# A change to a kernel

A Trainium2 kernel in raw Bass. Each change is traced through the code before it is run; then its result is given, and at the end why.

## The inputs

From the reference program:

~~~python
kernel_name = 'mk_dlrm_tower_d1_rec_r8_8b07ad'
~~~

The reference program's inputs, by name, type and shape:

~~~text
dense_ctx: float32 [2048, 16]
ids: int32 [2048, 39]
tbl_0: float32 [12500, 16]
tbl_1: float32 [1250, 16]
tbl_2: float32 [125000, 16]
tbl_3: float32 [1000, 16]
tbl_4: float32 [125000, 16]
tbl_5: float32 [12500, 16]
tbl_6: float32 [12500, 16]
tbl_7: float32 [1250, 16]
tbl_8: float32 [1250, 16]
tbl_9: float32 [1000, 16]
tbl_10: float32 [1000, 16]
tbl_11: float32 [1000, 16]
tbl_12: float32 [1000, 16]
tbl_13: float32 [1250, 16]
tbl_14: float32 [1250, 16]
tbl_15: float32 [1000, 16]
tbl_16: float32 [125000, 16]
tbl_17: float32 [12500, 16]
tbl_18: float32 [1250, 16]
tbl_19: float32 [1250, 16]
tbl_20: float32 [12500, 16]
tbl_21: float32 [125000, 16]
tbl_22: float32 [125000, 16]
tbl_23: float32 [1000, 16]
tbl_24: float32 [1250, 16]
tbl_25: float32 [1000, 16]
tbl_26: float32 [1000, 16]
tbl_27: float32 [1000, 16]
tbl_28: float32 [1000, 16]
tbl_29: float32 [12500, 16]
tbl_30: float32 [12500, 16]
tbl_31: float32 [1000, 16]
tbl_32: float32 [1000, 16]
tbl_33: float32 [12500, 16]
tbl_34: float32 [125000, 16]
tbl_35: float32 [125000, 16]
tbl_36: float32 [1250, 16]
tbl_37: float32 [1000, 16]
tbl_38: float32 [125000, 16]
W_top1: float32 [272, 512]
b_top1: float32 [512]
W_top2: float32 [512, 256]
b_top2: float32 [256]
W_top3: float32 [256, 1]
L0_rec_w0: float32 [39, 39, 128]
L0_rec_w1: float32 [39, 64, 128]
L0_rec_w2: float32 [39, 64, 128]
L0_rec_b0: float32 [128]
L0_rec_b1: float32 [128]
L0_rec_b2: float32 [128]
~~~

## The kernel

This version passes the check below.

~~~python
import concourse.bass as bass
from concourse import mybir
from contextlib import ExitStack
F32 = mybir.dt.float32
I32 = mybir.dt.int32
F32R = mybir.dt.float32r
ALU = mybir.AluOpType
ACT = mybir.ActivationFunctionType
AXIS = mybir.AxisListType
B, F, D, P = 2048, 39, 16, 128
S = 128
HALF = S // 2
GROUPS = B // P
CHUNKS = 4
CB = P // CHUNKS
N = CB * D
DIAG = 3
T0 = 7
R0 = DIAG * F
R0_LAST = 2 * F
TX = 20
WRAP = 20
COLS = B * D
QUAD = 4
RING = 4
SL0, SLX = -(-T0 // QUAD), TX // QUAD
SLC = SL0 + 2 * SLX
L0_FIRST = range(0, T0, QUAD)
FIRST_TILE = (0, 4, 16, 8, 12)
V, G = "VectorE", "GpSimd"
SPLITS = {0: [(0, 0, 4, V)],
          1: [(0, 0, 2, G), (1, 0, 2, G), (2, 0, 2, V), (2, 3, 1, V), (3, 0, 2, V), (4, 0, 2, V)],
          2: [(0, 0, 2, G), (1, 0, 2, G), (2, 0, 2, G), (2, 3, 1, G), (3, 0, 2, G), (3, 2, 2, G),
              (4, 0, 2, G)]}
EARLY = {1: 5, 2: 4}
SPLITS_C = sum(len(SPLITS[n]) for n in SPLITS)
def lows(n, engine):
    return sum(who == engine for _, _, _, who in SPLITS[n])
LOWS_C = {who: sum(lows(n, who) for n in SPLITS) for who in (V, G)}
COPIES_C = lows(1, V)
assert lows(0, G) == lows(2, V) == 0
GATHERS_AHEAD = 20
GATHERS_AT = [range(20, 30), range(30, F), range(0, 10), range(10, 20)]
PARTS = 6
PLACES, tile = {}, 0
for n in (1, 0, 2):
    PLACES[n] = []
    for _, _, m, _ in SPLITS[n]:
        if tile % PARTS + m > PARTS:
            tile = 0
        PLACES[n].append(tile % PARTS)
        tile += m if m > 1 else 0
assert all(place + m <= PARTS for n in SPLITS for (_, _, m, _), place in zip(SPLITS[n], PLACES[n]))
SPLIT_TILES = {n: [(FIRST_TILE if n else L0_FIRST)[k] + at + i
                   for k, at, m, _ in SPLITS[n] for i in range(m) if m > 1] for n in SPLITS}
PLAIN_TILES = {n: [t for t in range(TX - 1 if n else T0) if t not in SPLIT_TILES[n]] for n in SPLITS}
W_ORDER = (1, 2, 0)
W_SPLITS = {n: len(SPLIT_TILES[n]) + (n > 0) for n in SPLITS}
X0_DIAG_DMAS, X0_PAIRS_DMAS, ST_DMAS = 2 * DIAG, 3, 4
RAW_DMAS, WEIGHT_DMAS, TOP_DMAS = 2, 3, 10
H1, H2, DENSE = 512, 256, 16
DENSE_ROWS = 2 * 32 + DENSE
BT2, WT3 = 3 + H1 // P, 3 + (H1 + H2) // P
COLUMNS = WT3 + H2 // P
NB = 512
assert CB < NB < B and len(SPLITS[0]) == 1
def top_order():
    steps = []
    for n in range(B // NB + 1):
        if n < B // NB:
            steps += [("h1", n, m) for m in range(H1 // P)]
        if n > 0:
            steps += [("h2", n - 1, m) for m in range(H2 // P)] + [("y", n - 1, 0)]
    return steps
TOP_ORDER = top_order()
TOP_STEPS = len(TOP_ORDER)
def last_h1(n):
    return TOP_ORDER.index(("h1", n, H1 // P - 1)) + 1
def build(nc, tables, ids, dense_t, w0f, w0s, w1, w2, small, wt1, wt1c, wt2, out):
    xt = nc.dram_tensor("x0_transposed", [F + WRAP, COLS], F32, kind="Internal").ap()
    sums = nc.dram_tensor("sums", [2, P, B], F32, kind="Internal").ap()
    ctx = ExitStack()
    with ctx:
        def sb(name, shape, dt=F32):
            return ctx.enter_context(nc.sbuf_tensor(name, shape, dt))
        def ps(name):
            return ctx.enter_context(nc.psum_tensor(name, [P, N], F32))
        def sem(name):
            return ctx.enter_context(nc.semaphore(name))
        x0_pairs = [sb(f"x0_pairs{i}", [P, TX, N]) for i in range(2)]
        x0_diag = sb("x0_diag", [P, T0 + 1, N])
        prod = sb("prod", [P, RING, QUAD, N])
        hi_parts = sb("hi_parts", [P, PARTS, N], F32R)
        lo_parts = sb("lo_parts", [P, PARTS, N], F32R)
        half_parts = sb("half_parts", [P, N], F32R)
        logit01 = sb("logit01", [P, NB])
        logit2 = sb("logit2", [P, NB])
        idx = sb("idx", [P, F], I32)
        emb = sb("emb", [P, F * D])
        stage = sb("stage", [P, CHUNKS, D // 2, CB])
        ident = sb("ident", [P, P])
        w_plain = [sb(f"w{n}_plain", [P, len(PLAIN_TILES[n]), S]) for n in SPLITS]
        w_hi = [sb(f"w{n}_hi", [P, W_SPLITS[n], S], F32R) for n in SPLITS]
        w_lo = [sb(f"w{n}_lo", [P, W_SPLITS[n], S], F32R) for n in SPLITS]
        columns = sb("columns", [P, COLUMNS])
        b0_sb, b1_sb, b2_sb = (columns[:, i:i + 1] for i in range(3))
        bt1_sb, bt2_sb, wt3_sb = (columns[:, i:j] for i, j in ((3, BT2), (BT2, WT3), (WT3, COLUMNS)))
        def early_part(first, tiles):
            return x0_pairs[1][:, first:first + 4, :].rearrange("p a n -> p (a n)")[:, 0:tiles * S]
        w0_raw, w0_swapped = early_part(0, T0)[0:R0], early_part(4, T0)[0:R0]
        w_raw = [w0_raw[:, 0:W_SPLITS[0] * S], early_part(8, W_SPLITS[1]), early_part(12, W_SPLITS[2])]
        def top_part(first, n):
            return x0_pairs[0][:, first:first + n, :].rearrange("p a n -> p (a n)")
        wt1a_sb, wt1b_sb, wt1c_sb = top_part(0, 1), top_part(1, 1), top_part(2, 1)[0:DENSE_ROWS]
        wt2_sb = top_part(3, 2).rearrange("p (t n) -> p t n", n=H2)
        dense_sb = top_part(5, 4)[0:DENSE_ROWS]
        h2_sb = top_part(9, 4).rearrange("p (i m n) -> p i m n", i=2, n=NB)
        y_sb = top_part(5, 4)[96:97]
        early01, early2 = top_part(17, 3), top_part(13, 3)
        window01, window2 = logit01[:, NB - P:], logit2[:, NB - P:]
        h1_sb = x0_diag[:].rearrange("p (i m) n -> p i m n", i=2)
        dense_parts = hi_parts[0:DENSE_ROWS, 0:B // N].rearrange("p t n -> p (t n)")
        wt1c_parts = half_parts[0:DENSE_ROWS]
        z = [ps("z0"), ps("z1"), ps("z2")]
        hi_copy = ctx.enter_context(nc.psum_tensor("hi_copy", [P, 2, N], F32))
        turned = [hi_copy[:, 0, :], hi_copy[:, 1, :]]
        direct01 = ps("direct01")
        xk1, xk2 = ps("xk1"), ps("xk2")
        xk0 = xk2
        top = [z[0], z[1], direct01, xk1, xk2, z[2]]
        swapped_in = sem("swapped_in")
        raw_in = sem("raw_in")
        w0_summed = sem("w0_summed")
        w_hi_ready = sem("w_hi_ready")
        w_split = sem("w_split")
        weights_in = sem("weights_in")
        top_weights_in = sem("top_weights_in")
        ident_zero = sem("ident_zero")
        ident_ready = sem("ident_ready")
        first_idx_in = sem("first_idx_in")
        idx_in = sem("idx_in")
        waits_held = sem("waits_held")
        gathered = sem("gathered")
        turned_ready = sem("turned_ready")
        stage_ready = sem("stage_ready")
        xt_stored = sem("xt_stored")
        x0_diag_in = sem("x0_diag_in")
        x0_pairs_in = [sem(f"x0_pairs_in{i}") for i in range(2)]
        prod_ready = sem("prod_ready")
        hi_ready = sem("hi_ready")
        hi_copied = sem("hi_copied")
        xk0_ready = sem("xk0_ready")
        lo_ready = {V: sem("lo_vector_ready"), G: sem("lo_gpsimd_ready")}
        slot_free = sem("slot_free")
        xk_ready = [sem("xk1_ready"), sem("xk2_ready")]
        direct01_ready = sem("direct01_ready")
        direct2_ready = sem("direct2_ready")
        summed01 = sem("summed01")
        summed2 = sem("summed2")
        windows_zero = sem("windows_zero")
        window01_stored = sem("window01_stored")
        window2_stored = sem("window2_stored")
        h_ready = sem("h_ready")
        h_relu = sem("h_relu")
        top_hi_ready = sem("top_hi_ready")
        top_lo_ready = sem("top_lo_ready")
        y_stored = sem("y_stored")
        def low_part(engine, layer, pos, at, m, place, copy, done):
            held, rows = prod[:, pos % RING], P if layer else R0
            if m == 1:
                hi = direct01[0:HALF] if copy else half_parts[0:HALF].bitcast(F32)
                engine.tensor_tensor(half_parts[0:HALF], held[0:HALF, at, :], hi,
                                     ALU.subtract).then_inc(done, 1)
            else:
                hi = (hi_copy[0:rows, 0:m, :] if copy else
                      hi_parts[0:rows, place:place + m, :].bitcast(F32))
                engine.tensor_tensor(lo_parts[0:rows, place:place + m, :], held[0:rows, at:at + m, :],
                                     hi, ALU.subtract).then_inc(done, 1)
        def diag_band(engine, chunk, i):
            rows = slice(i * F, (i + 1) * F)
            shifted = bass.AP(tensor=chunk.tensor, offset=chunk[i:i + F].offset,
                              ap=[[COLS, F], [DIAG * COLS, T0], [1, N]])
            engine.dma_start(x0_diag[rows, 0:T0, :], shifted).then_inc(x0_diag_in, 16)
            engine.dma_start(x0_diag[rows, T0, :], chunk[0:F]).then_inc(x0_diag_in, 16)
        def pairs_half(engine, chunk, c, half):
            src = chunk[half:half + F - 1].rearrange("(t two) n -> t two n", two=2)[:, 0, :]
            engine.dma_start(x0_pairs[c % 2][half * HALF:(half + 1) * HALF, 0:TX - 1, :],
                             src.partition_broadcast(HALF)).then_inc(x0_pairs_in[c % 2], 16)
        block = ctx.enter_context(nc.Block())
        @block.sync
        def _(sp):
            sp.dma_start(idx[:], ids[0:P, :]).then_inc(first_idx_in, 16)
            sp.dma_start(w0_swapped, w0s).then_inc(swapped_in, 16)
            sp.dma_start(w0_raw, w0f).then_inc(swapped_in, 16)
            plain = [len(PLAIN_TILES[n]) for n in (1, 2)]
            for raw, w, first in zip(w_raw[1:], (w1, w2), plain):
                sp.dma_start(raw.rearrange("p (t s) -> p t s", s=S), w[:, first:]).then_inc(raw_in, 16)
            loads = [(w_plain[1][:], w1[:, 0:plain[0]]), (w_plain[2][:], w2[:, 0:plain[1]]),
                     (columns[:], small)]
            assert len(loads) == WEIGHT_DMAS
            for dst, src in loads:
                sp.dma_start(dst, src).then_inc(weights_in, 16)
            sums_done = sp.alloc_register("sums_done")
            slots_done = sp.alloc_register("slots_done")
            def ahead(value):
                return value if isinstance(value, int) else sp.snap(value)
            def store_group(bt):
                first = ahead(bt * (P * D))
                sp.wait_ge(stage_ready, 2 * (bt + 1))
                cols = xt[:, bass.ds(first, P * D)].rearrange(
                    "f (c e n) -> f c e n", c=CHUNKS, e=2)
                for half in range(2):
                    src = stage[half:2 * F:2].rearrange("p c d b -> p c (d b)")
                    sp.dma_start(cols[0:F, :, half, :], src).then_inc(xt_stored, 16)
                    sp.dma_start(cols[F:F + WRAP, :, half, :], src[0:WRAP]).then_inc(xt_stored, 16)
            def load_chunk(bt, c):
                first = ahead(bt * (P * D) + c * N)
                sums = bt * CHUNKS + c
                slots = sums * SLC - SLC + SL0 + 1
                if not isinstance(bt, int):
                    sp.reg_mov(sums_done, sums)
                    sp.reg_mov(slots_done, slots)
                    sums, slots = sums_done, slots_done
                if c == 0:
                    sp.wait_ge(xt_stored, 16 * ST_DMAS * (bt + 1))
                if not (isinstance(bt, int) and bt == c == 0):
                    sp.wait_ge(summed2, sums)
                chunk = xt[:, bass.ds(first, N)]
                for i in range(DIAG - 1):
                    diag_band(sp, chunk, i)
                if isinstance(bt, int) and bt == c == 0:
                    sp.wait_ge(x0_diag_in, 16 * X0_DIAG_DMAS)
                else:
                    sp.wait_ge(prod_ready, slots)
                pairs_half(sp, chunk, c, 0)
                src = chunk[F - 1:F].rearrange("o n -> (o n)")
                sp.dma_start(x0_pairs[c % 2][:, TX - 1, :], src.partition_broadcast(P)
                             ).then_inc(x0_pairs_in[c % 2], 16)
            def store_window(which, bt):
                window, stored = ((window01, window01_stored), (window2, window2_stored))[which]
                cols = sums[which, :, bass.ds(ahead(bt * P), P)]
                sp.dma_start(cols, window).then_inc(stored, 16)
            def load_top():
                sp.wait_ge(prod_ready, (GROUPS * CHUNKS - 1) * SLC + SL0 + 1)
                sp.wait_ge(window01_stored, 16 * GROUPS)
                sp.wait_ge(window2_stored, 16 * GROUPS)
                loads = [
                    (wt1a_sb[0:HALF], wt1[HALF:P]), (wt1a_sb[HALF:P], wt1[0:HALF]),
                    (wt1b_sb, wt1[P:2 * P]), (wt1c_sb, wt1c),
                    (wt2_sb, wt2.rearrange("(t p) n -> p t n", p=P)), (dense_sb, dense_t),
                    (early01, sums[0, :, P:P + B - NB]), (early2, sums[1, :, P:P + B - NB]),
                    (logit01[:, 0:NB - P], sums[0, :, P + B - NB:]),
                    (logit2[:, 0:NB - P], sums[1, :, P + B - NB:]),
                ]
                assert len(loads) == TOP_DMAS
                for dst, src in loads:
                    sp.dma_start(dst, src).then_inc(top_weights_in, 16)
            store_group(0)
            sp.wait_ge(w0_summed, 2)
            sp.wait_ge(w_split, 3)
            load_chunk(0, 0)
            def group(bt, last):
                for c in range(CHUNKS):
                    if c == 0:
                        sp.wait_ge(summed01, bt * CHUNKS + 1)
                        store_window(0, bt)
                    if c == 1:
                        sp.wait_ge(summed2, bt * CHUNKS + 2)
                        store_window(1, bt)
                    if c == 2 and not last:
                        store_group(bt + 1)
                    if c < CHUNKS - 1:
                        load_chunk(bt, c + 1)
                    elif not last:
                        load_chunk(bt + 1, 0)
                    else:
                        load_top()
            sp.wait_ge(windows_zero, 1)
            with sp.Fori(0, GROUPS - 1) as bt:
                group(bt, False)
            group(GROUPS - 1, True)
            sp.wait_ge(h_relu, TOP_STEPS)
            sp.dma_start(out, y_sb).then_inc(y_stored, 16)
            sp.wait_ge(y_stored, 16)
        @block.gpsimd
        def _(pool):
            nc.gpsimd.memset(ident[:], 0.0).then_inc(ident_zero, 1)
            pool.wait_ge(ident_zero, 1)
            nc.gpsimd.affine_select(out=ident[:], in_=ident[:], compare_op=ALU.not_equal, fill=1.0,
                                    base=0, pattern=[[-1, P]], channel_multiplier=1
                                    ).then_inc(ident_ready, 1)
            def load_indices(bt):
                pool.dma_start(idx[:], ids[bass.ds(bt * P, P), :]).then_inc(idx_in, 16)
            def start_group(bt, first):
                if first:
                    pool.wait_ge(first_idx_in, 16)
                else:
                    pool.wait_ge(idx_in, 16 * bt)
                    pool.wait_ge(turned_ready, 2 * bt)
                    pool.sem_inc(waits_held, 1)
            def gather(fields):
                for f in fields:
                    nc.gpsimd.indirect_dma_start(
                        out=emb[:, f * D:(f + 1) * D], out_offset=None, in_=tables[f],
                        in_offset=bass.IndirectOffsetOnAxis(ap=idx[:, f:f + 1], axis=0),
                    ).then_inc(gathered, 16)
            def lows_of(n, chunk, done, split, pos):
                for i, (k, at, m, who) in enumerate(SPLITS[n]):
                    if who == G:
                        pool.wait_ge(hi_ready, split + i + 1)
                        if done > 0:
                            pool.wait_ge(lo_ready[G], chunk * LOWS_C[G] + done)
                        low_part(nc.gpsimd, n, pos + k, at, m, PLACES[n][i], False, lo_ready[G])
                        done += 1
                return done
            def group(bt, fields_at):
                for c in range(CHUNKS):
                    chunk = bt * CHUNKS + c
                    split, pos = len(SPLITS[0]) + chunk * SPLITS_C, SL0 + c * SLC
                    done = lows_of(1, chunk, 0, split, pos)
                    if c == 2 and len(fields_at[c]):
                        start_group(bt + 2, False)
                    gather(fields_at[c])
                    split, pos = split + len(SPLITS[1]), pos + SLX
                    if not (isinstance(bt, int) and bt == GROUPS - 1 and c == CHUNKS - 1):
                        split, pos = split + len(SPLITS[0]), pos + SL0
                    lows_of(2, chunk, done, split, pos)
                    if c == 1 and len(fields_at[2]):
                        pool.wait_ge(gathered, 16 * (bt + 2) * F)
                        pool.sem_inc(waits_held, 1)
                        load_indices(bt + 2)
            start_group(0, True)
            gather(range(F))
            pool.wait_ge(gathered, 16 * F)
            load_indices(1)
            start_group(1, False)
            gather(range(0, GATHERS_AHEAD))
            with pool.Fori(0, GROUPS - 2) as bt:
                group(bt, GATHERS_AT)
            group(GROUPS - 2, GATHERS_AT[:2] + [range(0)] * 2)
            group(GROUPS - 1, [range(0)] * CHUNKS)
        @block.vector
        def _(dve):
            dve.sem_inc(slot_free, RING)
            nc.vector.memset(window01, 0.0).then_inc(summed01, 1)
            nc.vector.memset(window2, 0.0).then_inc(windows_zero, 1)
            dve.wait_ge(swapped_in, 32)
            split = W_SPLITS[0] * S
            nc.vector.tensor_tensor(w_raw[0], w_raw[0], w0_swapped[:, 0:split], ALU.add
                                    ).then_inc(w0_summed, 1)
            nc.vector.tensor_tensor(w_plain[0][0:R0].rearrange("p t s -> p (t s)"), w0_raw[:, split:],
                                    w0_swapped[:, split:], ALU.add).then_inc(w0_summed, 1)
            for i, n in enumerate(W_ORDER):
                rows = w_raw[n].shape[0]
                dve.wait_ge(w_hi_ready, i + 1)
                nc.vector.tensor_tensor(w_lo[n][0:rows].rearrange("p t s -> p (t s)"), w_raw[n],
                                        w_hi[n][0:rows].bitcast(F32).rearrange("p t s -> p (t s)"),
                                        ALU.subtract).then_inc(w_split, 1)
            def product(slot, pos, a, xk):
                rows, n = a.shape[0], a.shape[1]
                dve.wait_ge(slot_free, slot + 1)
                nc.vector.tensor_tensor(prod[0:rows, pos % RING, 0:n, :], a,
                                        xk.unsqueeze(1).broadcast_to([rows, n, N]),
                                        ALU.mult).then_inc(prod_ready, 1)
            def subtract(late, split):
                for n, pos, copy, place, k, at, m, who in late:
                    if who == V:
                        if copy is None:
                            dve.wait_ge(hi_ready, split + 1)
                        else:
                            dve.wait_ge(hi_copied, copy + 1)
                        low_part(nc.vector, n, pos + k, at, m, place, copy is not None, lo_ready[V])
                    split += 1
                return split
            def splits_of(n, pos, slot, chunk):
                copies, here = 0, []
                for s, place in zip(SPLITS[n], PLACES[n]):
                    copy = chunk * COPIES_C + copies if n == 1 else None
                    copies += s[3] == V
                    if s[0] == slot:
                        here.append((n, pos, copy, place, *s))
                return here
            def products(n, copies, xk, slot, pos, late, split, chunk):
                first_tile, rows, tiles = (FIRST_TILE, P, TX) if n else (L0_FIRST, R0, T0)
                for k, first in enumerate(first_tile):
                    product(slot + k, pos + k, copies[0:rows, first:min(first + QUAD, tiles), :],
                            xk[0:rows])
                    split = subtract(late, split)
                    late = splits_of(n, pos, k, chunk)
                return late, split
            def sum01(bt, c):
                dve.wait_ge(direct01_ready, 2 * (bt * CHUNKS + c) + 2)
                if c == 0:
                    dve.wait_ge(window01_stored, 16 * (bt + 1))
                nc.vector.tensor_reduce(window01[:, c * CB:(c + 1) * CB],
                                        direct01[:].rearrange("p (d b) -> p b d", b=CB),
                                        AXIS.X, ALU.add).then_inc(summed01, 1)
            def sum2(bt, c):
                dve.wait_ge(direct2_ready, bt * CHUNKS + c + 1)
                if c == 1:
                    dve.wait_ge(window2_stored, 16 * (bt + 1))
                at = (c + CHUNKS - 1) % CHUNKS * CB
                nc.vector.tensor_reduce(window2[:, at:at + CB],
                                        z[2][:].rearrange("p (d b) -> p b d", b=CB),
                                        AXIS.X, ALU.add).then_inc(summed2, 1)
            dve.wait_ge(xk0_ready, 1)
            late, split = products(0, x0_diag, xk0, 0, 0, [], 0, 0)
            subtract(late, split)
            nc.vector.memset(z[2][:], 0.0).then_inc(summed2, 1)
            def group(bt, last):
                for c in range(CHUNKS):
                    chunk = bt * CHUNKS + c
                    slot, pos = SL0 + chunk * SLC, SL0 + c * SLC
                    split = len(SPLITS[0]) + chunk * SPLITS_C
                    copies = x0_pairs[c % 2]
                    dve.wait_ge(x0_pairs_in[c % 2],
                                16 * X0_PAIRS_DMAS * (bt * (CHUNKS // 2) + c // 2 + 1))
                    dve.wait_ge(xk_ready[0], chunk + 1)
                    late, split = products(1, copies, xk1, slot, pos, [], split, chunk)
                    slot, pos = slot + SLX, pos + SLX
                    if not (last and c == CHUNKS - 1):
                        dve.wait_ge(xk0_ready, chunk + 2)
                        late, split = products(0, x0_diag, xk0, slot, pos, late, split, chunk)
                        slot, pos = slot + SL0, pos + SL0
                    split = subtract(late, split)
                    sum2(bt, c)
                    dve.wait_ge(xk_ready[1], chunk + 1)
                    for k in range(SLX):
                        product(slot + k, pos + k, copies[:, FIRST_TILE[k]:FIRST_TILE[k] + QUAD, :],
                                xk2[:])
                        if k == 1:
                            sum01(bt, c)
            with dve.Fori(0, GROUPS - 1) as bt:
                group(bt, False)
            group(GROUPS - 1, True)
            dve.wait_ge(top_hi_ready, 1)
            rows = slice(DENSE_ROWS - DENSE, DENSE_ROWS)
            nc.vector.tensor_tensor(wt1c_parts[rows], wt1c_sb[rows], wt1c_parts[rows].bitcast(F32),
                                    ALU.subtract).then_inc(top_lo_ready, 1)
            for n in range(B // NB):
                if n == 1:
                    sum2(GROUPS, 0)
                dve.wait_ge(top_hi_ready, n + 2)
                rows, cols = slice(32, 64), slice(n * NB, (n + 1) * NB)
                nc.vector.tensor_tensor(dense_parts[rows, cols], dense_sb[rows, cols],
                                        dense_parts[rows, cols].bitcast(F32),
                                        ALU.subtract).then_inc(top_lo_ready, 1)
        @block.scalar
        def _(act):
            def fill_stage(bt):
                if not (isinstance(bt, int) and bt == 0):
                    act.wait_ge(xt_stored, 16 * ST_DMAS * bt)
                for q in range(2):
                    act.wait_ge(turned_ready, 2 * bt + q + 1)
                    nc.scalar.copy(stage[0:2 * F, :, 4 * q:4 * q + 4, :].rearrange("p c d b -> p d c b"),
                                   turned[q][0:2 * F, :].rearrange("p (d c b) -> p d c b", d=4, c=CHUNKS)
                                   ).then_inc(stage_ready, 1)
            def round_splits(n, some, slot, pos, used_by, chunk):
                rows = P if n else R0
                for i, ((k, at, m, who), place) in list(enumerate(zip(SPLITS[n], PLACES[n])))[some]:
                    act.wait_ge(prod_ready, slot + k + 1)
                    held = prod[0:rows, (pos + k) % RING]
                    if m == 1:
                        nc.scalar.copy(half_parts[:], held[:, at, :]).then_inc(hi_ready, 1)
                    else:
                        act.wait_ge(slot_free, RING + used_by[place + m - 1] + 1)
                        nc.scalar.copy(hi_parts[0:rows, place:place + m, :], held[:, at:at + m, :]
                                       ).then_inc(hi_ready, 1)
                        used_by.update({place + i: slot + k for i in range(m)})
                    if n == 1 and who == V:
                        copies = [s for s in SPLITS[1][0:i] if s[3] == V]
                        if m == 1:
                            nc.scalar.copy(direct01[0:HALF].bitcast(F32R), held[0:HALF, at, :]
                                           ).then_inc(hi_copied, 1)
                        else:
                            if any(s[2] == m for s in copies):
                                last = max(j for j, s in enumerate(copies) if s[2] == m)
                                act.wait_ge(lo_ready[V],
                                            len(SPLITS[0]) + chunk * LOWS_C[V] + last + 1)
                            nc.scalar.copy(hi_copy[:, 0:m, :].bitcast(F32R), held[:, at:at + m, :]
                                           ).then_inc(hi_copied, 1)
            def hand_on(layer, xk, b, slots):
                act.wait_ge(slot_free, RING + slots)
                nc.scalar.activation(xk[0:HALF], z[layer][0:HALF], ACT.Relu, bias=b[0:HALF])
                nc.scalar.activation(xk[HALF:P], z[layer][0:HALF], ACT.Relu, bias=b[0:HALF]
                                     ).then_inc(xk_ready[layer], 1)
            def chunk_columns(bt, c):
                first = bt * (P * D) + c * N
                return xt[:, bass.ds(first if isinstance(bt, int) else act.snap(first), N)]
            def load_last_band(bt, c):
                if c == 0:
                    act.wait_ge(xt_stored, 16 * ST_DMAS * (bt + 1))
                act.wait_ge(summed2, bt * CHUNKS + c)
                diag_band(nc.scalar, chunk_columns(bt, c), DIAG - 1)
            def load_second_half(bt, c):
                if c == 0:
                    act.wait_ge(xt_stored, 16 * ST_DMAS * (bt + 1))
                pairs_half(nc.scalar, chunk_columns(bt, c), c, 1)
            def copy_xk0(chunk):
                act.wait_ge(x0_diag_in, 16 * X0_DIAG_DMAS * (chunk + 1))
                nc.scalar.copy(xk0[0:R0], x0_diag[0:R0, T0, :]).then_inc(xk0_ready, 1)
            def direct_0():
                nc.scalar.activation(direct01[HALF:P], z[0][HALF:P], ACT.Relu, bias=b0_sb[HALF:P]
                                     ).then_inc(direct01_ready, 1)
            def direct_2(chunk, slots):
                act.wait_ge(slot_free, RING + slots)
                act.wait_ge(summed2, chunk + 1)
                nc.scalar.activation(z[2][:], z[2][:], ACT.Relu, bias=b2_sb
                                     ).then_inc(direct2_ready, 1)
            act.wait_ge(raw_in, 16 * RAW_DMAS)
            for n in W_ORDER:
                if n == 0:
                    act.wait_ge(w0_summed, 1)
                nc.scalar.copy(w_hi[n][0:w_raw[n].shape[0]].rearrange("p t s -> p (t s)"), w_raw[n]
                               ).then_inc(w_hi_ready, 1)
            act.wait_ge(weights_in, 16 * WEIGHT_DMAS)
            fill_stage(0)
            act.wait_ge(xt_stored, 16 * ST_DMAS)
            act.wait_ge(w0_summed, 2)
            act.wait_ge(w_split, 3)
            diag_band(nc.scalar, chunk_columns(0, 0), DIAG - 1)
            copy_xk0(0)
            pairs_half(nc.scalar, chunk_columns(0, 0), 0, 1)
            assert len(SPLITS[0]) == 1
            (k, at, m, _), = SPLITS[0]
            act.wait_ge(prod_ready, k + 1)
            nc.scalar.copy(hi_parts[0:R0, 0:m, :], prod[0:R0, k, at:at + m, :]).then_inc(hi_ready, 1)
            hand_on(0, xk1, b0_sb, SL0)
            direct_0()
            load_last_band(0, 1)
            def group(bt, last):
                before = SL0 + bt * CHUNKS * SLC
                used_by = {place + i: before - SLX + k for (k, _, m, _), place
                           in zip(SPLITS[2], PLACES[2]) if m > 1 for i in range(m)}
                for c in range(CHUNKS):
                    chunk = bt * CHUNKS + c
                    slot, pos = SL0 + chunk * SLC, SL0 + c * SLC
                    act.wait_ge(prod_ready, slot + 1)
                    if c == 2 and not last:
                        act.wait_ge(stage_ready, 2 * (bt + 2))
                    if c < CHUNKS - 1:
                        load_second_half(bt, c + 1)
                    elif not last:
                        load_second_half(bt + 1, 0)
                    round_splits(1, slice(0, EARLY[1]), slot, pos, used_by, chunk)
                    direct_2(chunk, slot)
                    if not (last and c == CHUNKS - 1):
                        copy_xk0(chunk + 1)
                    round_splits(1, slice(EARLY[1], None), slot, pos, used_by, chunk)
                    slot, pos = slot + SLX, pos + SLX
                    if not (last and c == CHUNKS - 1):
                        round_splits(0, slice(0, None), slot, pos, used_by, chunk)
                        act.wait_ge(prod_ready, slot + SL0)
                    hand_on(1, xk2, b1_sb, slot)
                    nc.scalar.activation(direct01[0:HALF], z[1][HALF:P], ACT.Relu, bias=b1_sb[HALF:P]
                                         ).then_inc(direct01_ready, 1)
                    if c + 2 < CHUNKS:
                        load_last_band(bt, c + 2)
                    elif not last:
                        load_last_band(bt + 1, c + 2 - CHUNKS)
                    if last and c == CHUNKS - 1:
                        round_splits(2, slice(0, None), slot, pos, used_by, chunk)
                    else:
                        slot, pos = slot + SL0, pos + SL0
                        round_splits(2, slice(0, EARLY[2]), slot, pos, used_by, chunk)
                        hand_on(0, xk1, b0_sb, slot)
                        act.wait_ge(summed01, chunk + 2)
                        direct_0()
                        round_splits(2, slice(EARLY[2], None), slot, pos, used_by, chunk)
                    if c == 1 and not last:
                        fill_stage(bt + 1)
            with act.Fori(0, GROUPS - 1) as bt:
                group(bt, False)
            group(GROUPS - 1, True)
            act.wait_ge(top_weights_in, 16 * TOP_DMAS)
            act.wait_ge(slot_free, RING + SLC * CHUNKS * GROUPS)
            nc.scalar.copy(wt1c_parts, wt1c_sb).then_inc(top_hi_ready, 1)
            for n in range(B // NB):
                cols = slice(n * NB, (n + 1) * NB)
                nc.scalar.copy(dense_parts[:, cols], dense_sb[:, cols]).then_inc(top_hi_ready, 1)
                if n == 0:
                    direct_2(GROUPS * CHUNKS, SLC * CHUNKS * GROUPS)
            for step, (kind, n, m) in enumerate(TOP_ORDER):
                act.wait_ge(h_ready, step + 1)
                acc = top[step % len(top)]
                if kind == "h1":
                    nc.scalar.activation(h1_sb[:, n % 2, m, :], acc[:], ACT.Relu,
                                         bias=bt1_sb[:, m:m + 1]).then_inc(h_relu, 1)
                elif kind == "h2":
                    nc.scalar.activation(h2_sb[:, n % 2, m, :], acc[:], ACT.Relu,
                                         bias=bt2_sb[:, m:m + 1]).then_inc(h_relu, 1)
                else:
                    nc.scalar.copy(y_sb[:, n * NB:(n + 1) * NB], acc[0:1, :]).then_inc(h_relu, 1)
        @block.tensor
        def _(pe):
            def transpose_group(bt):
                pe.wait_ge(gathered, 16 * F * (bt + 1))
                if not (isinstance(bt, int) and bt == 0):
                    pe.wait_ge(stage_ready, 2 * bt)
                for d in range(D // 2):
                    ins = nc.tensor.transpose(turned[d // 4][0:2 * F, d % 4 * P:(d % 4 + 1) * P],
                                              emb[:, d:F * D:D // 2], ident[:])
                    if d % 4 == 3:
                        ins.then_inc(turned_ready, 1)
            def plain_part(n, t, i, held, first, last):
                rows = P if n else R0_LAST if t + i == T0 - 1 else R0
                w = w_plain[n][0:rows, PLAIN_TILES[n].index(t + i), :]
                return nc.tensor.matmul(z[n][:], w, held[0:rows, i, :], start=first, stop=last)
            def split_part(n, t, s, place, lows, first, last):
                _, at, m, who = s
                hi, lo = w_hi[n], w_lo[n]
                pe.wait_ge(lo_ready[who], lows[who] + 1)
                if m == 1:
                    terms = [(lo[:, W_SPLITS[n] - 1, :], half_parts[:]),
                             (hi[:, W_SPLITS[n] - 1, :], half_parts[:])]
                else:
                    terms = []
                    for i in range(m):
                        j = SPLIT_TILES[n].index(t + at + i)
                        rows = P if n else R0
                        p_hi, p_lo = hi_parts[0:rows, place + i, :], lo_parts[0:rows, place + i, :]
                        w_h, w_l = hi[0:rows, j, :], lo[0:rows, j, :]
                        terms += [(w_l, p_hi), (w_h, p_lo), (w_h, p_hi)]
                for i, (w, x) in enumerate(terms):
                    ins = nc.tensor.matmul(z[n][:], w, x, start=(first and i == 0),
                                           stop=(last and i == len(terms) - 1))
                return ins
            def layer(n, slot, pos, lows):
                first_tile = FIRST_TILE if n else L0_FIRST
                last_slot = len(first_tile) - 1
                for k, t in enumerate(first_tile):
                    held = prod[:, (pos + k) % RING]
                    here = [s for s in zip(SPLITS[n], PLACES[n]) if s[0][0] == k]
                    places = range(QUAD if n else min(QUAD, T0 - t))
                    plain = [i for i in places
                             if not any(at <= i < at + m for (_, at, m, _), _ in here)]
                    pe.wait_ge(prod_ready, slot + k + 1)
                    for i in plain:
                        ins = plain_part(n, t, i, held, k == 0 and i == plain[0],
                                         k == last_slot and not here and i == plain[-1])
                    for i, (s, place) in enumerate(here):
                        ins = split_part(n, t, s, place, lows, False,
                                         k == last_slot and i == len(here) - 1)
                        lows[s[3]] = lows[s[3]] + 1
                    ins.then_inc(slot_free, 1)
            def layer0(slot, pos, lows):
                pe.wait_ge(prod_ready, slot + SL0)
                held = prod[:, (pos + SL0 - 1) % RING]
                t = L0_FIRST[SL0 - 1]
                for i in range(T0 - t):
                    plain_part(0, t, i, held, i == 0, False)
                s, = SPLITS[0]
                split_part(0, 0, s, PLACES[0][0], lows, False, True).then_inc(slot_free, SL0)
                lows[s[3]] = lows[s[3]] + 1
            pe.wait_ge(ident_ready, 1)
            transpose_group(0)
            pe.wait_ge(w0_summed, 2)
            pe.wait_ge(w_split, 3)
            pe.wait_ge(weights_in, 16 * WEIGHT_DMAS)
            layer0(0, 0, {V: 0, G: 0})
            def group(bt, last):
                for c in range(CHUNKS):
                    chunk = bt * CHUNKS + c
                    slot, pos = SL0 + chunk * SLC, SL0 + c * SLC
                    lows = {V: len(SPLITS[0]) + chunk * LOWS_C[V], G: chunk * LOWS_C[G]}
                    pe.wait_ge(direct01_ready, 2 * chunk + 1)
                    layer(1, slot, pos, lows)
                    slot, pos = slot + SLX, pos + SLX
                    if not (last and c == CHUNKS - 1):
                        layer0(slot, pos, lows)
                        slot, pos = slot + SL0, pos + SL0
                    if c == 1 and not last:
                        transpose_group(bt + 1)
                    pe.wait_ge(summed2, chunk + 2)
                    layer(2, slot, pos, lows)
            with pe.Fori(0, GROUPS - 1) as bt:
                group(bt, False)
            group(GROUPS - 1, True)
            pe.wait_ge(top_weights_in, 16 * TOP_DMAS)
            pe.wait_ge(summed01, GROUPS * CHUNKS + 1)
            pe.wait_ge(summed2, GROUPS * CHUNKS + 1)
            pe.wait_ge(direct01_ready, 2 * GROUPS * CHUNKS)
            for step, (kind, n, m) in enumerate(TOP_ORDER):
                acc = top[step % len(top)]
                if step == len(top) - 1:
                    pe.wait_ge(summed2, GROUPS * CHUNKS + 2)
                if step >= len(top):
                    pe.wait_ge(h_relu, step - len(top) + 1)
                cols, rows = slice(n * NB, (n + 1) * NB), slice(m * P, (m + 1) * P)
                if kind == "h1":
                    of_chunk = (logit01, logit2) if n == B // NB - 1 else (
                        early01[:, cols], early2[:, cols])
                    terms = [(wt1a_sb[:, rows], of_chunk[0][:]), (wt1b_sb[:, rows], of_chunk[1][:]),
                             (wt1c_parts[:, rows], dense_parts[:, cols])]
                elif kind == "h2":
                    pe.wait_ge(h_relu, last_h1(n))
                    terms = [(wt2_sb[:, k, rows], h1_sb[:, n % 2, k, :]) for k in range(H1 // P)]
                else:
                    pe.wait_ge(h_relu, step)
                    terms = [(wt3_sb[:, k:k + 1], h2_sb[:, n % 2, k, :]) for k in range(H2 // P)]
                for k, (w, x) in enumerate(terms):
                    if kind == "h1" and k == len(terms) - 1:
                        pe.wait_ge(top_lo_ready, n + 2)
                    ins = nc.tensor.matmul(acc[0:w.shape[1]], w, x, start=(k == 0),
                                           stop=(k == len(terms) - 1))
                ins.then_inc(h_ready, 1)
def kernel(**inputs):
    import numpy as np
    import concourse.bacc as bacc
    from concourse.bass_utils import run_bass_kernel_spmd
    raw = {k: np.asarray(v) for k, v in inputs.items()}
    h = np.arange(F)
    w0 = raw["L0_rec_w0"]
    w0f = np.zeros((R0, T0, S), w0.dtype)
    w0s = np.zeros((R0, T0, S), w0.dtype)
    for j in range(F // 2 + 1):
        t, rows = j // DIAG, slice(j % DIAG * F, (j % DIAG + 1) * F)
        w0f[rows, t] = w0[h, (h + j) % F]
        if j > 0:
            w0s[rows, t] = w0[(h + j) % F, h]
    def by_tile(w, n):
        rows = w.reshape(F * HALF, S)
        tiles = [rows[t * P:(t + 1) * P] for t in PLAIN_TILES[n] + SPLIT_TILES[n]]
        tiles.append(np.concatenate([rows[(TX - 1) * P:]] * 2))
        return np.ascontiguousarray(np.stack(tiles, axis=1))
    def thrice(rows):
        out = np.zeros((DENSE_ROWS, rows.shape[1]), rows.dtype)
        for first in (0, 32, 64):
            out[first:first + DENSE] = rows
        return out
    arrays = {f"in_tbl_{f}": raw[f"tbl_{f}"] for f in range(F)}
    arrays.update(
        in_ids=raw["ids"],
        in_dense_t=thrice(raw["dense_ctx"].T),
        in_wt1c=thrice(raw["W_top1"][2 * P:]),
        in_w0f=w0f.reshape(R0, T0 * S),
        in_w0s=w0s.reshape(R0, T0 * S),
        in_w1=by_tile(raw["L0_rec_w1"], 1),
        in_w2=by_tile(raw["L0_rec_w2"], 2),
        in_small=np.concatenate([raw[k].reshape(-1, P) for k in (
            "L0_rec_b0", "L0_rec_b1", "L0_rec_b2", "b_top1", "b_top2", "W_top3")]).T.copy(),
        in_wt1=raw["W_top1"],
        in_wt2=raw["W_top2"],
    )
    nc = bacc.Bacc("TRN2", target_bir_lowering=False, num_devices=1)
    aps = {k: nc.dram_tensor(k, a.shape, mybir.dt.from_np(a.dtype), kind="ExternalInput").ap()
           for k, a in arrays.items()}
    out = nc.dram_tensor("out_y", (1, B), F32, kind="ExternalOutput").ap()
    names = ["ids", "dense_t", "w0f", "w0s", "w1", "w2", "small", "wt1", "wt1c", "wt2"]
    build(nc, [aps[f"in_tbl_{f}"] for f in range(F)], *(aps["in_" + k] for k in names), out)
    r = run_bass_kernel_spmd(nc, [arrays], core_ids=[0])
    return r.results[0]["out_y"].reshape(B, 1)
~~~

## The check

Each version is built for the chip and then run in the instruction-level simulator with its race detector on. The run must end, and the outputs must be finite and agree with the reference within bounds. A version can fail by a data race, a semaphore race, a deadlock, NaN or inf, wrong values, a read of memory that it has not written, or a refusal by the build. The simulator fills memory that was never written with NaN and refuses most reads of bytes that still belong to an earlier tile.

## Change 1, to the kernel above

~~~diff
--- before.py
+++ after.py
@@ -28,17 +28,17 @@
 L0_FIRST = range(0, T0, QUAD)
 FIRST_TILE = (0, 4, 16, 8, 12)
 V, G = "VectorE", "GpSimd"
-SPLITS = {0: [(0, 0, 4, V)],
+SPLITS = {0: [(0, 0, 2, V)],
           1: [(0, 0, 2, G), (1, 0, 2, G), (2, 0, 2, V), (2, 3, 1, V), (3, 0, 2, V), (4, 0, 2, V)],
-          2: [(0, 0, 2, G), (1, 0, 2, G), (2, 0, 2, G), (2, 3, 1, G), (3, 0, 2, G), (3, 2, 2, G),
+          2: [(0, 0, 2, G), (1, 0, 2, G), (2, 0, 2, G), (2, 3, 1, G), (3, 0, 2, G), (3, 2, 2, V),
               (4, 0, 2, G)]}
 EARLY = {1: 5, 2: 4}
 SPLITS_C = sum(len(SPLITS[n]) for n in SPLITS)
 def lows(n, engine):
     return sum(who == engine for _, _, _, who in SPLITS[n])
 LOWS_C = {who: sum(lows(n, who) for n in SPLITS) for who in (V, G)}
-COPIES_C = lows(1, V)
-assert lows(0, G) == lows(2, V) == 0
+COPIES_C = lows(1, V) + lows(2, V)
+assert lows(0, G) == 0
 GATHERS_AHEAD = 20
 GATHERS_AT = [range(20, 30), range(30, F), range(0, 10), range(10, 20)]
 PARTS = 6
@@ -46,8 +46,6 @@
 for n in (1, 0, 2):
     PLACES[n] = []
     for _, _, m, _ in SPLITS[n]:
-        if tile % PARTS + m > PARTS:
-            tile = 0
         PLACES[n].append(tile % PARTS)
         tile += m if m > 1 else 0
 assert all(place + m <= PARTS for n in SPLITS for (_, _, m, _), place in zip(SPLITS[n], PLACES[n]))
@@ -63,7 +61,7 @@
 BT2, WT3 = 3 + H1 // P, 3 + (H1 + H2) // P
 COLUMNS = WT3 + H2 // P
 NB = 512
-assert CB < NB < B and len(SPLITS[0]) == 1
+assert CB < NB < B and all(k == 0 for k, _, _, _ in SPLITS[0])
 def top_order():
     steps = []
     for n in range(B // NB + 1):
@@ -373,9 +371,9 @@
                     split += 1
                 return split
             def splits_of(n, pos, slot, chunk):
-                copies, here = 0, []
+                copies, here = lows(1, V) if n == 2 else 0, []
                 for s, place in zip(SPLITS[n], PLACES[n]):
-                    copy = chunk * COPIES_C + copies if n == 1 else None
+                    copy = chunk * COPIES_C + copies if n else None
                     copies += s[3] == V
                     if s[0] == slot:
                         here.append((n, pos, copy, place, *s))
@@ -425,11 +423,15 @@
                     split = subtract(late, split)
                     sum2(bt, c)
                     dve.wait_ge(xk_ready[1], chunk + 1)
+                    late = []
                     for k in range(SLX):
                         product(slot + k, pos + k, copies[:, FIRST_TILE[k]:FIRST_TILE[k] + QUAD, :],
                                 xk2[:])
                         if k == 1:
                             sum01(bt, c)
+                        split = subtract(late, split)
+                        late = splits_of(2, pos, k, chunk)
+                    subtract(late, split)
             with dve.Fori(0, GROUPS - 1) as bt:
                 group(bt, False)
             group(GROUPS - 1, True)
@@ -455,6 +457,7 @@
                     nc.scalar.copy(stage[0:2 * F, :, 4 * q:4 * q + 4, :].rearrange("p c d b -> p d c b"),
                                    turned[q][0:2 * F, :].rearrange("p (d c b) -> p d c b", d=4, c=CHUNKS)
                                    ).then_inc(stage_ready, 1)
+            assert lows(2, V) <= 1
             def round_splits(n, some, slot, pos, used_by, chunk):
                 rows = P if n else R0
                 for i, ((k, at, m, who), place) in list(enumerate(zip(SPLITS[n], PLACES[n])))[some]:
@@ -467,8 +470,8 @@
                         nc.scalar.copy(hi_parts[0:rows, place:place + m, :], held[:, at:at + m, :]
                                        ).then_inc(hi_ready, 1)
                         used_by.update({place + i: slot + k for i in range(m)})
-                    if n == 1 and who == V:
-                        copies = [s for s in SPLITS[1][0:i] if s[3] == V]
+                    if n and who == V:
+                        copies = [s for s in SPLITS[n][0:i] if s[3] == V]
                         if m == 1:
                             nc.scalar.copy(direct01[0:HALF].bitcast(F32R), held[0:HALF, at, :]
                                            ).then_inc(hi_copied, 1)
@@ -521,10 +524,10 @@
             diag_band(nc.scalar, chunk_columns(0, 0), DIAG - 1)
             copy_xk0(0)
             pairs_half(nc.scalar, chunk_columns(0, 0), 0, 1)
-            assert len(SPLITS[0]) == 1
-            (k, at, m, _), = SPLITS[0]
-            act.wait_ge(prod_ready, k + 1)
-            nc.scalar.copy(hi_parts[0:R0, 0:m, :], prod[0:R0, k, at:at + m, :]).then_inc(hi_ready, 1)
+            for (k, at, m, _), place in zip(SPLITS[0], PLACES[0]):
+                act.wait_ge(prod_ready, k + 1)
+                nc.scalar.copy(hi_parts[0:R0, place:place + m, :], prod[0:R0, k, at:at + m, :]
+                               ).then_inc(hi_ready, 1)
             hand_on(0, xk1, b0_sb, SL0)
             direct_0()
             load_last_band(0, 1)
@@ -536,8 +539,6 @@
                     chunk = bt * CHUNKS + c
                     slot, pos = SL0 + chunk * SLC, SL0 + c * SLC
                     act.wait_ge(prod_ready, slot + 1)
-                    if c == 2 and not last:
-                        act.wait_ge(stage_ready, 2 * (bt + 2))
                     if c < CHUNKS - 1:
                         load_second_half(bt, c + 1)
                     elif not last:
@@ -566,9 +567,10 @@
                         hand_on(0, xk1, b0_sb, slot)
                         act.wait_ge(summed01, chunk + 2)
                         direct_0()
+                        if c == 1 and not last:
+                            fill_stage(bt + 1)
+                            act.wait_ge(stage_ready, 2 * (bt + 2))
                         round_splits(2, slice(EARLY[2], None), slot, pos, used_by, chunk)
-                    if c == 1 and not last:
-                        fill_stage(bt + 1)
             with act.Fori(0, GROUPS - 1) as bt:
                 group(bt, False)
             group(GROUPS - 1, True)
@@ -649,9 +651,13 @@
                 t = L0_FIRST[SL0 - 1]
                 for i in range(T0 - t):
                     plain_part(0, t, i, held, i == 0, False)
-                s, = SPLITS[0]
-                split_part(0, 0, s, PLACES[0][0], lows, False, True).then_inc(slot_free, SL0)
-                lows[s[3]] = lows[s[3]] + 1
+                for i in range(QUAD):
+                    if L0_FIRST[0] + i not in SPLIT_TILES[0]:
+                        plain_part(0, L0_FIRST[0], i, prod[:, pos % RING], False, False)
+                for i, (s, place) in enumerate(zip(SPLITS[0], PLACES[0])):
+                    ins = split_part(0, 0, s, place, lows, False, i == len(SPLITS[0]) - 1)
+                    lows[s[3]] = lows[s[3]] + 1
+                ins.then_inc(slot_free, SL0)
             pe.wait_ge(ident_ready, 1)
             transpose_group(0)
             pe.wait_ge(w0_summed, 2)
~~~

### Trace

1. The hunks in order.
- `SPLITS[0]` becomes `(0, 0, 2, V)`, and the layer 2 split at index 5, `(3, 2, 2, ...)`, moves from G to V. `COPIES_C` counts layer 2 copies and one assertion is relaxed.
- `PLACES` loses its reset of `tile`.
- The `len(SPLITS[0]) == 1` assertion is loosened.
- `splits_of` gives layer 2 a copy index, so `hi_copied` and `hi_copy` serve layer 2.
- The VectorE layer 2 loop gains `late`/`subtract`.
- ScalarE asserts `lows(2, V) <= 1` and `round_splits` copies to `hi_copy` for n=2.
- The initial layer 0 split uses `PLACES[0]`.
- The `stage_ready` wait leaves c==2, and `fill_stage` plus that wait move ahead of the late layer 2 splits at c==1.
- TensorE `layer0` gains plain tiles from the first slot and a loop over splits.

2. Places. For n=1, `tile` runs 0,2,4,6,6,8,10, giving places 0,2,4,0,0,2. For n=0 the place is 10%6=4, and `tile` becomes 12. For n=2 the places are 0,2,4,0,0,2,4. The largest place+m is 6, so the assertion holds without the reset.

3. Layer 0 weights. `SPLIT_TILES[0]`=[0,1], `PLAIN_TILES[0]`=[2..6], `W_SPLITS[0]`=2. The VectorE sums cover 2*128 columns for `w_raw[0]` and 5*128=640 for `w_plain[0]`, which has five tiles. The plain buffer grows by 1024 bytes per partition, while `w_hi` and `w_lo` shrink by 1024 each; space falls.

4. Are all seven layer 0 tiles multiplied exactly once? `layer0` waits `prod_ready, slot + SL0`, so both slots are filled. Tiles 4,5,6 come from the second slot, with start on i=0. The new loop takes i=2,3 from `prod[:, pos % RING]` at plain indices 0 and 1. `split_part` then does tiles 0,1 at place 4 and stops on its last term. `ins.then_inc(slot_free, SL0)` sits on the last matmul; the Trainium skill's TensorE page says matmuls complete in program order, so it covers the plain reads as well.

5. First trip of layer 0. ScalarE writes `hi_parts[0:R0, 4:6]` from slot 0. VectorE waits `hi_ready` >= 1 and writes `lo_parts[0:R0, 4:6]`. TensorE waits `lo_ready[V]` >= 1, then `slot_free` goes from 4 to 6. Could layer 1 of chunk 0 overwrite place 4 too soon? At bt=0, `before`=2 and `used_by[5]`=2-5+4=1, so the wait is `slot_free` >= 6. That is precisely the initial release.

6. Later reuse of places. Layer 0's split at place 4 waits for layer 1 slot k=2, its previous user. Layer 2 index 2 at place 4 waits for the layer 0 slot. Indices 4,5,6 wait for layer 2 k=0,1,2. On the next chunk the places 0/1, 2/3, 4/5 were last used at k=3,3,4, matching the dictionary rebuilt at the start of each group.

7. Counts. `LOWS_C` is V=4+1+1=6 and G=2+0+6=8; `SPLITS_C` stays 6+1+7=14. Per chunk ScalarE increments `hi_copied` four times in layer 1 and once in layer 2, and `COPIES_C`=5. Chunk 0 layer 2 waits 0+4+1=5; chunk 1's first wait is 6; chunk 3 layer 2 waits 20. VectorE emits layer 1, layer 0, layer 2, and TensorE's `lows` advance in that order. In the last chunk, without layer 0, both skip the same one. ScalarE's `lo_ready[V]` wait for layer 1 index 4 in chunk 1 is 1+6+0+1=8, the first V low of that chunk. GpSimd enumerates index 5 without acting, so index 6 still waits for its own `hi_ready`.

8. Does ScalarE's layer 2 write of `hi_copy` meet a VectorE read left from layer 1? `copies` is empty there, so no `lo_ready` wait is made. However, `hand_on(1, xk2, b1_sb, slot)` earlier waits `slot_free, RING + slot` with every layer 1 slot below `slot`. TensorE released those only after `lo_ready[V]` for all four layer 1 lows. Ordered.

9. Does the next chunk's layer 1 write of `hi_copy` meet the VectorE read for layer 2 index 5? Layer 1 index 2 likewise has no copy wait, and `direct_2` comes later. Its `hi_parts` wait on place 5 asks for layer 2 slot k=4, and TensorE released k=3 after V's low. The wait precedes both copies. Closed, also across the group edge, since `used_by` gives `before - SLX + 4` there.

10. `hi_copy` is also `turned`. At c==1 TensorE transposes after layers 1 and 0, having waited for all V lows of layer 1 and of chunk 0's layer 2; those banks are idle. ScalarE then reads in `fill_stage(bt + 1)` after `turned_ready`, waits `stage_ready, 2 * (bt + 2)`, which its own two copies complete, and only then writes index 5. The wait taken out at c==2 is thus met earlier.

11. Does the earlier `fill_stage` close a cycle? ScalarE waits for TensorE's transposes, which wait for `gathered` of group bt+1. GpSimd issues fields 30 to 38 at c==1 after `lows_of(1)` and before `lows_of(2)`, so nothing there needs late layer 2 splits. `xt_stored` is needed only for the earlier group. TensorE reaches the transposes after layer 0, whose split ScalarE has already made.

12. VectorE in layer 2: at k=4 it makes product 4, needing layer 2 slot 0 free, then subtracts index 5. Slot 0 needs only GpSimd index 0, in the early splits. `sum01` at k=1 comes before any V low, so ScalarE's `summed01` wait is met. ScalarE index 5 needs product k=3 and slot k=1 free. Neither depends on VectorE's pending subtract. The last chunk runs all seven splits at once with the same needs.

13. Operand check. The new subtract reads `prod` in SBUF and `hi_copy` in PSUM, one PSUM input, and writes `lo_parts[0:P, 2:4]`. Ring position `pos + 3` is held until TensorE frees k=3, after that low. TensorE sees `hi_parts` as well, because `hi_copied` follows the `hi_parts` copy on ScalarE, a strict FIFO.

14. Weighing. The riskiest access is the layer 2 use of `hi_copy`, shared with layer 1 and the transposes; `act.wait_ge(slot_free, RING + used_by[place + m - 1] + 1)`, `hand_on(1, ...)` and the moved `stage_ready` wait close its three sides. Counts agree and no cycle was found, so a pass is forecast.

Verdict before the run: it passes the check (chance of passing: 88 in 100).

### Result

The version passed the check. It also gave the right result on a Trainium2 chip.

## Why change 1 passed

A near version read memory that it had not written, or went out of bounds:

~~~text
RuntimeError: Attempt to read data for sbuf tensor hi_parts (id: 10) accessed memory that's uninitialized
~~~

From that version to this one:

~~~diff
--- before.py
+++ after.py
@@ -62,5 +62,5 @@
 COLUMNS = WT3 + H2 // P
 NB = 512
-assert CB < NB < B and len(SPLITS[0]) == 1
+assert CB < NB < B and all(k == 0 for k, _, _, _ in SPLITS[0])
 def top_order():
     steps = []
@@ -525,8 +525,8 @@
             copy_xk0(0)
             pairs_half(nc.scalar, chunk_columns(0, 0), 0, 1)
-            assert len(SPLITS[0]) == 1
-            (k, at, m, _), = SPLITS[0]
-            act.wait_ge(prod_ready, k + 1)
-            nc.scalar.copy(hi_parts[0:R0, 0:m, :], prod[0:R0, k, at:at + m, :]).then_inc(hi_ready, 1)
+            for (k, at, m, _), place in zip(SPLITS[0], PLACES[0]):
+                act.wait_ge(prod_ready, k + 1)
+                nc.scalar.copy(hi_parts[0:R0, place:place + m, :], prod[0:R0, k, at:at + m, :]
+                               ).then_inc(hi_ready, 1)
             hand_on(0, xk1, b0_sb, SL0)
             direct_0()
@@ -652,7 +652,11 @@
                 for i in range(T0 - t):
                     plain_part(0, t, i, held, i == 0, False)
-                s, = SPLITS[0]
-                split_part(0, 0, s, PLACES[0][0], lows, False, True).then_inc(slot_free, SL0)
-                lows[s[3]] = lows[s[3]] + 1
+                for i in range(QUAD):
+                    if L0_FIRST[0] + i not in SPLIT_TILES[0]:
+                        plain_part(0, L0_FIRST[0], i, prod[:, pos % RING], False, False)
+                for i, (s, place) in enumerate(zip(SPLITS[0], PLACES[0])):
+                    ins = split_part(0, 0, s, place, lows, False, i == len(SPLITS[0]) - 1)
+                    lows[s[3]] = lows[s[3]] + 1
+                ins.then_inc(slot_free, SL0)
             pe.wait_ge(ident_ready, 1)
             transpose_group(0)
~~~

The easiest break is the first layer 0 split. Layer 1 leaves `tile` at 10, so with the split cut to m=2 `PLACES[0][0]` is 10 % 6 = 4; 4+2 does not exceed 6, so the reset that was taken out would not have changed this. VectorE's `low_part` and TensorE's `split_part` both take that place and read `hi_parts[0:R0, 4:6]`. The opening copy on ScalarE now writes `hi_parts[0:R0, place:place + m, :]`, so its bytes are the ones read.

The near version still wrote `hi_parts[0:R0, 0:m, :]`, columns 0 and 1, and incremented `hi_ready` all the same. VectorE's wait for `hi_ready` >= 1 was therefore met while columns 4 and 5 had never been written; nothing else fills them before layer 1's third split. The message names `hi_parts` as uninitialized; the reader is likely VectorE's subtraction, since TensorE waits for its `lo_ready[V]`.

In the earlier passing kernel the split had m=4: 4+4 > 6 triggered the reset, the place was 0, and the literal `0:m` agreed with it.

The rule, from the code and the message: a semaphore counts a write but does not say where it landed, so writer and reader must use the same place. The version also gave the right result on a chip.

The trace in hindsight. Step 5 decided it: it put the opening copy at `hi_parts[0:R0, 4:6]`, the place VectorE reads, using the place found in step 2. Step 14 ranked `hi_copy` as riskiest; the near version's run shows that the opening place was at least as fragile. The pass settles, for the simulator, the doubts over reuse of `hi_copy` (steps 8 to 10) and over a cycle from the earlier `fill_stage` (step 11) or from VectorE's new layer 2 subtraction (step 12); the right result on the chip agrees, though one run does not prove an order. No step rested on left-out lines.

To carry over. When a change alters computed buffer places, check every hand-written first use outside the loop for a literal index that matched only the old place; a satisfied semaphore wait will not reveal the mismatch.
